# A change to a kernel

A Trainium2 kernel in Tile for eight cores. Each change is traced through the code before it is run; then its result is given, and at the end why.

## The inputs

From the reference program:

~~~python
kernel_name = 'mk_adaln_ffn_d1_seqx_r2_a36507'
~~~

The reference program's inputs, by name, type and shape, before any split over the cores:

~~~text
x: bfloat16 [4, 1024, 1024]
fside_BxSxS_0: bfloat16 [4, 1024, 1024]
cond_512: bfloat16 [4, 256]
L0_cond_w: bfloat16 [1024]
L0_cond_u: bfloat16 [1024]
L0_ffn_weight: bfloat16 [1024, 1024]
L0_ffn_bias: bfloat16 [1024]
~~~

## The kernel

This version passes the check below.

~~~python
from contextlib import ExitStack
from concourse import mybir, bass
from concourse.libnrt import PhysicalAddress, logical_to_physical_core_id, get_dma_mask_from_physical
from concourse.masks import make_identity
AF = mybir.ActivationFunctionType
OP = mybir.AluOpType
AX = mybir.AxisListType
ET = mybir.EngineType
BF = mybir.dt.bfloat16
F32 = mybir.dt.float32
CORES = ("core_a", "core_b", "hbm")
NB = 4
ORDER = """
c1 kca0 kcb0 eka0 cpe cw ekva0 c2 ce cs ekb0 c3 wred cu ekvb0 sl2
wsg id0a0 sd0a0 id0b0 c7 sd0b0 kc1 kc2 id10 sl0 c4 wd euk0 c6 in00 sd10
wpe0 c5 wpe1 sn00 wcp1 in10 aek2 ent sn10 wcp0 ek1 cde0 eukvo0 wbc euk1 ek2
ekm1 ekv1 cdo0 lne0 xb10 id01 eukve0 lno0 eukvo1 id11 sd01 rqe0 xb00 rqo0 sd11 cne0
eukve1 cno0 tabS nme0 nmo0 in01 sig3 ekv2 in11 a2a0 id02 sig0 sn01 cde1 sig1 id12
cdo1 g00 in02 kc3 sig2 g10 f0a0 tabE sn11 f0b0 lne1 sd02 lno1 in12 o00 rqe1
cne1 snd00 rqo1 sd12 cno1 nme1 xb12 aek3 f1a0 nmo1 a2a1 sn02 euk2 f1b0 xb01 o10
ek3 cde2 g01 snd10 id03 cdo2 lne2 g11 eukve2 rqe2 id13 f0a1 sn12 lno2 rqo2 xb11
f0b1 sd03 f1a1 sl3 eukvo2 o01 cne2 sd13 euk3 snd01 cno2 nme2 ekv3 nmo2 f1b1 o11
a2a2 cde3 xb13 cdo3 snd11 lne3 eukve3 in03 lno3 g02 xb02 in13 g12 rqe3 rqo3 xb03
f0a2 sn03 f0b2 eukvo3 sn13 o02 f1a2 snd02 cne3 cno3 nme3 nmo3 f1b2 a2a3 o12 snd12
g03 g13 wm f0xa3 f0xb3 f0ya3 o0x3 f0yb3 snd0x3 f1xa3 o0y3 f1xb3 snd0y3 f1ya3 o1x3 f1yb3
snd1x3 o1y3 snd1y3
""".split()
ENGINE = """
wred:S sl2:S wsg:V sl0:S c4:G wcp1:V wcp0:V eukvo0:G ekv1:V xb10:G eukve0:V eukvo1:V
xb00:G eukve1:G ekv2:G id02:V id12:G g00:V g10:G xb12:G xb01:G g01:V id03:V g11:V
eukve2:V id13:G xb11:G sl3:S eukvo2:G ekv3:G xb13:V eukve3:V g02:V xb02:G g12:V xb03:G
eukvo3:G g03:V g13:V
"""
EUK = 'dass'
INJ_DVE = '23'
K4 = True
XPE = ''
LATE = '123'
WARM = 12
PD = ''
Q2 = ''
E30 = 10686474581524.463
def input_shard_spec():
    return {
        "x": (None, CORES, None),
        "fside_BxSxS_0": (None, None, CORES),
        "L0_cond_w": (CORES,),
        "L0_cond_u": (CORES,),
        "L0_ffn_weight": (CORES, None),
    }
def kernel(tc, ins, outs):
    nc = tc.nc
    V, S, G, T, SP = nc.vector, nc.scalar, nc.gpsimd, nc.tensor, nc.sync
    x, kv, cond = ins["x"], ins["fside_BxSxS_0"], ins["cond_512"]
    w, u = ins["L0_cond_w"], ins["L0_cond_u"]
    wt, bias = ins["L0_ffn_weight"], ins["L0_ffn_bias"]
    out = outs[0]
    groups = [list(range(8))]
    with (
        tc.sbuf_pool(name="const", bufs=1) as cp,
        tc.sbuf_pool(name="work", bufs=2) as wp,
        tc.psum_pool(name="ptr", bufs=2) as ptr,
        tc.psum_pool(name="pu", bufs=2) as pu,
        tc.psum_pool(name="pf", bufs=2) as pf,
        tc.psum_pool(name="po", bufs=2) as po,
    ):
        wall = cp.tile([128, 8, 1024], BF, name="wall")
        arecv = [cp.tile([128, 8, 128], BF, name=f"arecv{b}") for b in range(NB)]
        quarters = {"2": Q2, "3": "01"}
        names = [
            [f"{h}{q}" for h in "01" for q in ("xy" if h in quarters.get(str(b), "") else " ")] for b in range(NB)
        ]
        names = [[nm.strip() for nm in ns] for ns in names]
        pieces = [
            [(512 * int(nm[0]) + 256 * (nm[1:] == "y"), 256 if nm[1:] else 512) for nm in ns] for ns in names
        ]
        orecv = [
            [cp.tile([128, 7, n], BF, name=f"orecv{b}_{lo}") for lo, n in pieces[b]] for b in range(NB)
        ]
        vts = [cp.tile([128, 2, n], BF, name=f"vt{i}") for i, n in enumerate((512, 512, 1024))]
        vt = [vts[0][:, :, :], vts[1][:, :, :], vts[2][:, :, 0:512], vts[2][:, :, 512:1024]]
        xt = [cp.tile([128, 8, 128], BF, name=f"xt{b}") for b in range(NB)]
        xrow = [cp.tile([128, 1024], BF, name=f"xrow{b}") for b in range(NB)]
        wsb = cp.tile([128, 1024], BF, name="wsb")
        condr = cp.tile([NB, 256], BF, name="condr")
        wu = cp.tile([128, 2], BF, name="wu")
        biasb = cp.tile([128, 1024], BF, name="biasb")
        def load_xrow(b):
            SP.dma_start(out=xrow[b][:], in_=x[b])
        with tc.manual_schedule(engines={ET.SP, ET.Activation}):
            for i, (lo, n) in enumerate(((0, 1), (1, 1), (2, 2))):
                SP.dma_start_transpose(out=vts[i][:], in_=kv[lo : lo + n].rearrange("b (m e) c -> (b m) (e c)", e=2))
            for b in range(NB):
                if str(b) not in XPE:
                    SP.dma_start_transpose(out=xt[b][:], in_=x[b])
            S.dma_start(out=condr[:], in_=cond[:, :])
            S.preload_act_table_set("natural_log_exp_and_others")
            S.dma_start(out=wu[:, 0:1], in_=w[:].rearrange("(c o) -> c o", o=1))
            S.dma_start(out=wu[:, 1:2], in_=u[:].rearrange("(c o) -> c o", o=1))
            S.dma_start(out=wsb[:], in_=wt[:, :])
            for b in map(int, XPE):
                load_xrow(b)
            SP.dma_start(out=biasb[:], in_=bias[:].rearrange("(o f) -> o f", o=1).broadcast_to([128, 1024]))
            for b in range(NB):
                if str(b) not in XPE + LATE:
                    load_xrow(b)
        pid = SP.partition_id()
        ident = cp.tile([128, 128], BF, name="ident")
        make_identity(nc, ident[:])
        def small(name, n=NB, p=128):
            return cp.tile([p, n], F32, name=name)
        ones, sums, sdiag = small("ones", 128, NB), small("sums", 1, NB), small("sdiag", NB, NB)
        tf, dec, dec2, fac, lnfac, cap, lnf, lna = (small(n) for n in ("tf", "dec", "dec2", "fac", "lnfac", "cap", "lnf", "lna"))
        half1, slackb, uf, eu, kcap, ew, e1, tiny, thirty, lnhalf, asum, al2 = (
            small(n, 1) for n in ("half1", "slackb", "uf", "eu", "kcap", "ew", "e1", "tiny", "thirty", "lnhalf", "asum", "al2")
        )
        diag = [cp.tile([128, 128], BF, name=f"diag{b}") for b in range(NB)]
        power = [ident, diag[0]] + [cp.tile([128, 128], BF, name=f"power{i}") for i in (2, 3) if K4]
        dec4 = small("dec4")
        sgn = cp.tile([128, 1024], BF, name="sgn")
        wdiag = cp.tile([128, 128], BF, name="wdiag")
        wmine = cp.tile([128, 1024], BF, name="wmine")
        dummy = cp.tile([128, 256], BF, name="dummy")
        xb = [[cp.tile([128, 512], F32, name=f"xb{b}{h}") for h in range(2)] for b in range(NB)]
        aek = {}
        for b in map(int, INJ_DVE):
            aek[b] = [cp.tile([128, 513], BF, name=f"aek{b}{e}") for e in range(2)]
            G.memset(aek[b][0][:, 512:513], 0.0)
            G.memset(aek[b][1][:, 0:1], 0.0)
        engine = {n: {"S": S, "V": V, "G": G}[e] for n, e in (p.split(":") for p in ENGINE.split())}
        st = [dict(v=vt[b]) for b in range(NB)]
        g = {}
        ops = {}
        with (
            tc.manual_schedule(engines={ET.Activation, ET.PE, ET.DVE, ET.Pool, ET.SP}),
            ExitStack() as stack,
        ):
            def ent():
                cc = g["cc"] = stack.enter_context(
                    tc.collective(
                        replica_groups=groups,
                        shared_outs=[wall[:]] + [t[:] for t in arecv] + [t[:] for ts in orecv for t in ts],
                        sems=1 + NB + sum(len(p) for p in pieces) + 3,
                    )
                )
                g["sw"], g["sa"], g["so"], g["loc"] = cc.sems[0], cc.sems[1 : 1 + NB], cc.sems[1 + NB : -3], cc.sems[-3:]
            sent = []
            def warm(n, pool=po, **kw):
                ps = pool.tile([128, 512], F32, **kw) if kw else pool.tile([128, 512], F32, name="pout")
                for _ in range(n):
                    T.matmul(ps[:, 0:256], dummy[:, 0:128], dummy[:], start=True, stop=True)
            def c1():
                V.tensor_reduce(sums[:], condr[:], AX.X, OP.add)
                V.tensor_scalar(sdiag[:], ident[0:NB, 0:NB], sums[:, 0:1], None, OP.mult)
            def cpe():
                g["pc"] = pu.tile([128, NB], F32, name="pc", tag="u")
                T.matmul(g["pc"][:], ones[:], sdiag[:], start=True, stop=True)
            def cw():
                S.activation(ew[:], wu[:, 0:1], AF.Exp)
                S.activation(e1[:], ew[:], AF.Exp, scale=-1.0, bias=lnhalf[:, 0:1])
            def c2():
                V.tensor_scalar(tf[:], g["pc"][:], -1.0, 80.0, OP.mult, OP.min)
            def ce():
                S.activation(tf[:], tf[:], AF.Exp)
            def c3():
                V.tensor_scalar(tf[:], tf[:], 1.0, None, OP.add)
                V.reciprocal(tf[:], tf[:])
                V.tensor_scalar(dec[:], tf[:], 1.0, e1[:, 0:1], OP.add, OP.mult)
                V.tensor_scalar(diag[0][:], ident[:], dec[:, 0:1], None, OP.mult)
                V.tensor_tensor(dec2[:], dec[:], dec[:], OP.mult)
                if K4:
                    V.tensor_scalar(power[2][:], ident[:], dec2[:, 0:1], None, OP.mult)
                    V.tensor_scalar(power[3][:], ident[:], dec2[:, 0:1], dec[:, 0:1], OP.mult, OP.mult)
                    V.tensor_tensor(dec4[:], dec2[:], dec2[:], OP.mult)
            def cs():
                V.tensor_copy(uf[:], wu[:, 1:2])
                V.tensor_scalar(slackb[:], uf[:], -1.0, 30.0, OP.mult, OP.add)
                V.tensor_scalar(kcap[:], slackb[:], 30.0, 88.0, OP.max, OP.min)
            def cu():
                S.activation(eu[:], uf[:], AF.Exp)
            def c4():
                eng = engine["c4"]
                eng.tensor_scalar(fac[:], tf[:], 0.2, 0.8, OP.mult, OP.add)
                eng.tensor_scalar(cap[:], fac[:], 1e8, None, OP.mult)
                for b in range(1, NB):
                    eng.tensor_scalar(diag[b][:], ident[:], dec[:, b : b + 1], None, OP.mult)
            def c7():
                S.activation(lnf[:], tf[:], AF.Ln, scale=0.5, bias=half1[:, 0:1])
            def c6():
                V.tensor_scalar(lna[:], lnf[:], ew[:, 0:1], None, OP.subtract)
            def c5():
                S.activation(lnfac[:], fac[:], AF.Ln)
            def wred():
                if engine["wred"] is S:
                    S.activation(wmine[:], wsb[:], AF.Abs, accum_out=asum[:, 0:1])
                else:
                    V.tensor_reduce(asum[:], wsb[:], AX.X, OP.add, apply_absolute_value=True)
            def wsg():
                engine["wsg"].tensor_scalar(sgn[:], wsb[:], 0.0, 0.5, OP.is_ge, OP.subtract)
            def wd():
                V.tensor_scalar(al2[:], asum[:], 2.0 / 1024.0, None, OP.mult)
                V.tensor_scalar(wdiag[:], ident[:], al2[:, 0:1], None, OP.mult)
            def wpe(h):
                g[h] = po.tile([128, 512], F32, name="pout")
                for i in range(4):
                    cb = h * 4 + i
                    T.matmul(g[h][:, i * 128 : (i + 1) * 128], sgn[:, cb * 128 : (cb + 1) * 128], wdiag[:], start=True, stop=True)
            def wcp(h):
                cols = slice(h * 512, (h + 1) * 512)
                if engine[f"wcp{h}"] is S:
                    S.activation(wmine[:, cols], g[h][:], AF.Copy)
                else:
                    V.tensor_copy(wmine[:, cols], g[h][:])
            def wbc():
                cc = g["cc"]
                inc = cc.remote_dma_broadcast_einops(wall[:], wmine[:], remote_sem=g["sw"], repeat="R p f -> S p R f")
                cc.wait_inc(g["sw"], inc, acquire=[wall[:]])
            def sig_t(b):
                pt = st[b]["sigt"] = ptr.tile([128, 8, 128], BF, name="pt")
                for j in range(8):
                    T.transpose(pt[:, j, :], xrow[b][:, j * 128 : (j + 1) * 128], ident[:])
            def sigmoid(b):
                S.activation(xt[b][:], st[b]["sigt"][:] if str(b) in XPE else xt[b][:], AF.Sigmoid)
            def kc0(h):
                kc = st[0][f"kc{h}"] = cp.tile([128, 2, 256], BF, name=f"kc0{h}")
                V.tensor_scalar(kc[:], vt[0][:, :, 256 * h : 256 * h + 256], 30.0, None, OP.min)
            def ek0(h):
                ek = st[0][f"ek{h}"] = cp.tile([128, 2, 256], BF, name=f"ek0{h}")
                S.activation(ek[:], st[0][f"kc{h}"][:], AF.Exp)
            def ekv0(h):
                if h == 0:
                    st[0]["ekv"] = wp.tile([128, 2, 512], BF, name="ekv")
                cols = slice(256 * h, 256 * h + 256)
                V.tensor_tensor(st[0]["ekv"][:, :, cols], st[0][f"ek{h}"][:], st[0]["v"][:, :, cols], OP.mult)
            def id00(h):
                ea, eb = st[0]["ek0"], st[0].get("ek1")
                up = st[0][f"ud0{h}"] = pu.tile([128, 512], F32, name="up", tag="u")
                cur = ea if h == 0 else eb
                T.matmul(up[:, 0:256], ident[:], cur[:, 0, :], start=True, stop=False)
                if h == 1:
                    T.matmul(up[:, 0:1], diag[0][:], ea[:, 1, 255:256], start=False, stop=False)
                T.matmul(up[:, 1:256], diag[0][:], cur[:, 1, 0:255], start=False, stop=True)
            def sd00(h):
                a2 = dec2[:, 0:1].broadcast_to([128, 256])
                if h == 0:
                    st[0]["rd0"] = wp.tile([128, 512], BF, name="rd0")
                res = st[0]["rd0"]
                cols = slice(256 * h, 256 * h + 256)
                V.tensor_tensor_scan(
                    res[:, cols], a2, st[0][f"ud0{h}"][:, 0:256], 0.0 if h == 0 else res[:, 255:256], OP.mult, OP.add
                )
            def id10():
                ea, eb = st[0]["ek0"], st[0]["ek1"]
                up = st[0]["ud1"] = pu.tile([128, 512], F32, name="up", tag="u")
                T.matmul(up[:, 0:256], ident[:], ea[:, 1, :], start=True, stop=False)
                T.matmul(up[:, 256:512], ident[:], eb[:, 1, :], start=False, stop=False)
                T.matmul(up[:, 0:255], diag[0][:], ea[:, 0, 1:256], start=False, stop=False)
                T.matmul(up[:, 255:511], diag[0][:], eb[:, 0, :], start=False, stop=True)
            def by4(t):
                return [t[:, r % 2, r // 2 :: 2] for r in range(4)]
            def mac(out_ap, i, src, start=False, stop=False):
                T.matmul(out_ap, power[i][:], src, start=start, stop=stop)
            def k4_id00(h):
                xs = by4(st[0][f"ek{h}"])
                up = st[0][f"ud0{h}"] = pu.tile([128, 512], F32, name="up", tag="u")
                mac(up[:, 0:128], 0, xs[0], start=True)
                if h == 1:
                    before = by4(st[0]["ek0"])
                    for i in (1, 2, 3):
                        mac(up[:, 0:1], i, before[4 - i][:, 127:128])
                for i in (1, 2, 3):
                    mac(up[:, 1:128], i, xs[4 - i][:, 0:127], stop=i == 3)
            def k4_sd00(h):
                if h == 0:
                    st[0]["rd0"] = wp.tile([128, 512], BF, name="rd0")
                res = st[0]["rd0"]
                V.tensor_tensor_scan(
                    res[:, 128 * h : 128 * h + 128],
                    dec4[:, 0:1].broadcast_to([128, 128]),
                    st[0][f"ud0{h}"][:, 0:128],
                    0.0 if h == 0 else res[:, 127:128],
                    OP.mult,
                    OP.add,
                )
            def k4_id10():
                xa, xc = by4(st[0]["ek0"]), by4(st[0]["ek1"])
                up = st[0]["ud1"] = pu.tile([128, 512], F32, name="up", tag="u")
                mac(up[:, 0:128], 0, xa[3], start=True)
                mac(up[:, 128:256], 0, xc[3])
                for i in (1, 2, 3):
                    mac(up[:, 0:127], i, xa[i - 1][:, 1:128])
                    mac(up[:, 127:255], i, xc[i - 1], stop=i == 3)
            def k4_inject(back):
                xs = by4(st[0]["ekv"])
                up = st[0][f"un{back}"] = pu.tile([128, 512], F32, name="up", tag="u")
                mac(up[:, 0:256], 0, xs[3 if back else 0], start=True)
                for i in (1, 2, 3):
                    if back:
                        mac(up[:, 0:255], i, xs[i - 1][:, 1:256], stop=i == 3)
                    else:
                        mac(up[:, 1:256], i, xs[4 - i][:, 0:255], stop=i == 3)
            def k4_scan(nm, back):
                res = st[0][f"r{nm}{back}"] = wp.tile([128, 512], BF, name=f"r{nm}{back}")
                step = -1 if back else 1
                V.tensor_tensor_scan(
                    res[:, 0:256][:, ::step],
                    dec4[:, 0:1].broadcast_to([128, 256]),
                    st[0][f"u{nm}{back}"][:, 0:256][:, ::step],
                    0.0,
                    OP.mult,
                    OP.add,
                )
            def k4_combine(nm, e):
                ctr = st[0]["euk"][:, e, :] if nm == "d" else st[0][f"eukv{e}"][:]
                ps = st[0][f"c{nm}{e}"] = pf.tile([128, 512], F32, name="ps", tag="f")
                mac(ps[:], 0, ctr, start=True)
                for r in (e, e + 2):
                    o = ps[:, r // 2 :: 2]
                    for i in (1, 2):
                        if nm == "n":
                            mac(o, abs(r - i), by4(st[0]["ekv"])[i])
                        else:
                            mac(o[:, 0:128], abs(r - i), by4(st[0]["ek0"])[i])
                            mac(o[:, 128:256], abs(r - i), by4(st[0]["ek1"])[i])
                    mac(o, r, st[0][f"r{nm}0"][:, 0:256])
                    mac(o, 3 - r, st[0][f"r{nm}1"][:, 0:256], stop=r == e + 2)
            def front_kc(b):
                st[b]["kc"] = wp.tile([128, 2, 512], BF, name="kc")
                V.tensor_scalar(st[b]["kc"][:], st[b]["v"][:], kcap[:, 0:1] if EUK[b] == "a" else 30.0, None, OP.min)
            def front_ek(b):
                st[b]["ek"] = st[b]["E"] = wp.tile([128, 2, 512], BF, name="E")
                S.activation(st[b]["ek"][:], st[b]["kc"][:], AF.Exp)
            def front_ekm(b):
                st[b]["ek"] = wp.tile([128, 2, 512], BF, name="ekm", bufs=1)
                V.tensor_scalar(st[b]["ek"][:], st[b]["E"][:], E30, None, OP.min)
            def front_aek(b):
                S.activation(aek[b][0][:, 0:512], st[b]["kc"][:, 0, :], AF.Exp, bias=lna[:, b : b + 1])
                S.activation(aek[b][1][:, 1:513], st[b]["kc"][:, 1, :], AF.Exp, bias=lna[:, b : b + 1])
            def front_ekv(b):
                st[b]["ekv"] = wp.tile([128, 2, 512], BF, name="ekv")
                engine[f"ekv{b}"].tensor_tensor(st[b]["ekv"][:], st[b]["ek"][:], st[b]["v"][:], OP.mult)
            def front_sl(b):
                st[b]["sl"] = wp.tile([128, 2, 512], F32, name="slack", bufs=2)
                if engine[f"sl{b}"] is V:
                    V.tensor_scalar(st[b]["sl"][:], st[b]["v"][:], uf[:, 0:1], 30.0, OP.add, OP.min)
                else:
                    S.activation(st[b]["sl"][:], st[b]["v"][:], AF.Relu, scale=-1.0, bias=slackb[:, 0:1])
            def front_euk(b):
                st[b]["euk"] = wp.tile([128, 2, 512], BF, name="euk")
                if EUK[b] == "a":
                    V.tensor_scalar(st[b]["euk"][:], st[b]["E"][:], eu[:, 0:1], E30, OP.mult, OP.min)
                elif engine[f"sl{b}"] is V:
                    S.activation(st[b]["euk"][:], st[b]["sl"][:], AF.Exp)
                else:
                    S.activation(st[b]["euk"][:], st[b]["sl"][:], AF.Exp, scale=-1.0, bias=thirty[:, 0:1])
            def front_eukv(b, e):
                st[b][f"eukv{e}"] = wp.tile([128, 512], BF, name=f"eukv{e}")
                engine[f"eukv{'eo'[e]}{b}"].tensor_tensor(st[b][f"eukv{e}"][:], st[b]["euk"][:, e, :], st[b]["v"][:, e, :], OP.mult)
            SRC = {"d": "ek", "n": "ekv"}
            def inject(b, nm, back):
                if b == 0 and (nm == "d" or K4):
                    return (k4_id10() if K4 else id10()) if nm == "d" else k4_inject(back)
                d, src = diag[b][:], st[b][SRC[nm]]
                if nm == "d" and b in aek:
                    up = st[b][f"u{nm}{back}"] = wp.tile([128, 512], BF, name=f"ub{back}")
                    eng = engine[f"id{back}{b}"]
                    if back:
                        eng.tensor_tensor(up[:], src[:, 1, :], aek[b][0][:, 1:513], OP.add)
                    else:
                        eng.tensor_tensor(up[:], src[:, 0, :], aek[b][1][:, 0:512], OP.add)
                    return
                up = pu.tile([128, 512], F32, name="up", tag="u")
                if not back:
                    T.matmul(up[:], ident[:], src[:, 0, :], start=True, stop=False)
                    T.matmul(up[:, 1:512], d, src[:, 1, 0:511], start=False, stop=True)
                else:
                    T.matmul(up[:], ident[:], src[:, 1, :], start=True, stop=False)
                    T.matmul(up[:, 0:511], d, src[:, 0, 1:512], start=False, stop=True)
                st[b][f"u{nm}{back}"] = up
            def scan(b, nm, back):
                if b == 0 and K4:
                    return k4_scan(nm, back)
                a2 = dec2[:, b : b + 1].broadcast_to([128, 512])
                up = st[b][f"u{nm}{back}"]
                res = wp.tile([128, 512], BF, name=f"r{nm}{back}")
                if not back:
                    V.tensor_tensor_scan(res[:], a2, up[:], 0.0, OP.mult, OP.add)
                else:
                    V.tensor_tensor_scan(res[:, ::-1], a2, up[:, ::-1], 0.0, OP.mult, OP.add)
                st[b][f"r{nm}{back}"] = res
            def combine(b, nm, e):
                if b == 0 and K4:
                    return k4_combine(nm, e)
                d = diag[b][:]
                ctr = st[b]["euk"][:, e, :] if nm == "d" else st[b][f"eukv{e}"][:]
                fe, bo = st[b][f"r{nm}0"], st[b][f"r{nm}1"]
                onto = nm == "d" and str(b) in PD
                if onto:
                    ps = st[b][f"pd{e}"]
                else:
                    ps = pf.tile([128, 512], F32, name="ps", tag="f")
                    T.matmul(ps[:], ident[:], ctr, start=True, stop=False)
                T.matmul(ps[:], d if e else ident[:], fe[:], start=False, stop=False, skip_group_check=onto)
                T.matmul(ps[:], ident[:] if e else d, bo[:], start=False, stop=True, skip_group_check=onto)
                st[b][f"c{nm}{e}"] = ps
            def centre(b, e):
                ps = st[b][f"pd{e}"] = pf.tile([128, 512], F32, name="ps", tag="f")
                src = st[b]["sl"][:, e, :]
                if engine[f"sl{b}"] is V:
                    S.activation(ps[:], src, AF.Exp)
                else:
                    S.activation(ps[:], src, AF.Exp, scale=-1.0, bias=thirty[:, 0:1])
            def ln(b, e):
                st[b][f"ln{e}"] = wp.tile([128, 512], F32, name=f"ln{e}", bufs=1)
                S.activation(st[b][f"ln{e}"][:], st[b][f"cd{e}"][:], AF.Ln, bias=tiny[:, 0:1])
            def rq(b, e):
                st[b][f"rq{e}"] = wp.tile([128, 512], BF, name=f"rq{e}")
                S.activation(st[b][f"rq{e}"][:], st[b][f"ln{e}"][:], AF.Exp, scale=-1.0, bias=lnfac[:, b : b + 1])
            def num(b, e):
                if "at" not in st[b]:
                    st[b]["at"] = wp.tile([128, 8, 128], BF, name="at")
                atv = st[b]["at"][:].rearrange("c s q -> c (s q)").rearrange("c (m e) -> c e m", e=2)
                V.scalar_tensor_tensor(atv[:, e, :], st[b][f"rq{e}"][:], cap[:, b : b + 1], st[b][f"cn{e}"][:], OP.min, OP.mult)
            def a2a(b):
                cc, sa = g["cc"], g["sa"]
                inc = cc.remote_dma_broadcast_einops(arecv[b][:], st[b]["at"][:], remote_sem=sa[b], rearrange="R p S q -> S p R q")
                cc.wait_inc(sa[b], inc, acquire=[arecv[b][:]])
                if b == 0:
                    for c in map(int, LATE):
                        G.memset(xrow[c][0:1, 0:1], 0.0)
                        load_xrow(c)
            def xbias(b, h):
                cols = slice(h * 512, (h + 1) * 512)
                engine[f"xb{h}{b}"].tensor_tensor(xb[b][h][:], xrow[b][:, cols], biasb[:, cols], OP.add)
            def gate(b, h):
                st[b][f"am{h}"] = wp.tile([128, 4, 128], BF, name=f"am{h}")
                blk = slice(4 * h, 4 * h + 4)
                engine[f"g{h}{b}"].tensor_tensor(st[b][f"am{h}"][:], arecv[b][:, blk, :], xt[b][:, blk, :], OP.mult)
            def ffn(b, i, part):
                lo, n = pieces[b][i]
                if part == 0:
                    st[b][f"po{i}"] = po.tile([128, 512], F32, name="pout")
                for r in range(4 * part, 4 * part + 4):
                    T.matmul(
                        st[b][f"po{i}"][:, 0:n],
                        st[b][f"am{part}"][:, r % 4, :],
                        wall[:, lo // 128 : (lo + n) // 128, r * 128 : (r + 1) * 128],
                        start=r == 0,
                        stop=r == 7,
                    )
            def ffn_out(b, i):
                lo, n = pieces[b][i]
                h, c = lo // 512, lo % 512
                ob = st[b][f"ob{i}"] = cp.tile([128, n], BF, name=f"ob{b}_{i}")
                V.tensor_tensor(ob[:], st[b][f"po{i}"][:, 0:n], xb[b][h][:, c : c + n], OP.add)
            def send(b, i):
                lo, n = pieces[b][i]
                cc, so, loc = g["cc"], g["so"], g["loc"]
                k = len(sent)
                sem, ob, dst_t = so[sum(len(p) for p in pieces[:b]) + i], st[b][f"ob{i}"], orecv[b][i]
                for arm in tc.SwitchCoreId([ET.Pool], n=128):
                    rank = arm.logical % 8
                    base = arm.logical - rank
                    node = arm.node_id_4
                    if rank == 0:
                        inc = 0
                        for r in range(1, 8):
                            src = logical_to_physical_core_id(base + r, node)
                            inc += bin(get_dma_mask_from_physical(src, arm.pa.phys)).count("1")
                        cc.wait_entry_barrier(synchronizes=[])
                        cc.wait_inc(sem, inc, acquire=[dst_t[:]])
                    else:
                        dst = PhysicalAddress.from_phys(logical_to_physical_core_id(base, node), node_id=node)
                        mask = get_dma_mask_from_physical(arm.pa.phys, dst.phys)
                        if k >= 3:
                            settle(k - 3, mask)
                        cc.remote_dma(
                            dst_t[:, rank - 1, :],
                            ob[:],
                            remote_sem=sem,
                            pid=dst.pnc,
                            routing_id=dst.rid,
                            dma_engine_mask=mask,
                            local_sem=loc[k % 3],
                        )
                sent.append(ob)
                ov = out[b].rearrange("(r q) o -> q r o", q=128)[:, :, lo : lo + n]
                with tc.If(pid == 0):
                    SP.dma_start(out=ov[:, 0, :], in_=ob[:])
                    SP.dma_start(out=ov[:, 1:8, :], in_=dst_t[:])
            def settle(k, mask):
                g["cc"].wait_inc(g["loc"][k % 3], bin(mask).count("1"), block_collective=True)
            def settle_all():
                for arm in tc.SwitchCoreId([ET.Pool], n=128):
                    rank = arm.logical % 8
                    if rank:
                        dst = PhysicalAddress.from_phys(
                            logical_to_physical_core_id(arm.logical - rank, arm.node_id_4), node_id=arm.node_id_4
                        )
                        mask = get_dma_mask_from_physical(arm.pa.phys, dst.phys)
                        for k in range(len(sent) - 3, len(sent)):
                            settle(k, mask)
            for f in (c1, cpe, cw, c2, ce, c3, cs, cu, c4, c5, c6, c7, wred, wsg, wd, wbc, ent):
                ops[f.__name__] = f
            ops["wm"] = lambda: warm(WARM, pu, name="up", tag="u")
            ops["tabS"] = lambda: S.preload_act_table_set("sigmoid_and_others")
            ops["tabE"] = lambda: S.preload_act_table_set("natural_log_exp_and_others")
            def add(name, f, *args):
                ops[name] = lambda: f(*args)
            for h in range(2):
                add(f"wpe{h}", wpe, h)
                add(f"wcp{h}", wcp, h)
                for nm, f in (("kc", kc0), ("ek", ek0), ("ekv", ekv0), ("id0", k4_id00 if K4 else id00), ("sd0", k4_sd00 if K4 else sd00)):
                    add(f"{nm}{'ab'[h]}0", f, h)
            for b in range(NB):
                for nm, f in (
                    ("kc", front_kc), ("ek", front_ek), ("ekv", front_ekv),
                    ("ekm", front_ekm), ("aek", front_aek), ("sl", front_sl), ("euk", front_euk), ("X", sig_t), ("sig", sigmoid), ("a2a", a2a),
                ):
                    add(f"{nm}{b}", f, b)
                for h in range(2):
                    e = "eo"[h]
                    for nm in "dn":
                        add(f"i{nm}{h}{b}", inject, b, nm, h)
                        add(f"s{nm}{h}{b}", scan, b, nm, h)
                        add(f"c{nm}{e}{b}", combine, b, nm, h)
                    for nm, f in (("eukv", front_eukv), ("ln", ln), ("rq", rq), ("nm", num)):
                        add(f"{nm}{e}{b}", f, b, h)
                    for nm, f in (("g", gate), ("xb", xbias)):
                        add(f"{nm}{h}{b}", f, b, h)
                    add(f"pd{e}{b}", centre, b, h)
                for i, nm in enumerate(names[b]):
                    add(f"o{nm}{b}", ffn_out, b, i)
                    add(f"snd{nm}{b}", send, b, i)
                    add(f"f{nm}a{b}", ffn, b, i, 0)
                    add(f"f{nm}b{b}", ffn, b, i, 1)
            V.memset(dummy[:], 0.0)
            V.memset(lnhalf[:], -0.6931471805599453)
            V.memset(tiny[:], 1e-19)
            V.memset(half1[:], 0.5)
            V.memset(thirty[:], 30.0)
            V.memset(ones[:], 1.0)
            warm(14)
            for name in ORDER:
                ops[name]()
            settle_all()
~~~

## The check

Each version is built for the chip and then run in the instruction-level simulator with its race detector on. The run must end, and the outputs must be finite and agree with the reference within bounds. A version can fail by a data race, a semaphore race, a deadlock, NaN or inf, wrong values, a read of memory that it has not written, or a refusal by the build. The simulator fills memory that was never written with NaN and refuses most reads of bytes that still belong to an earlier tile. Tile gives a tile its slot at its first write; tiles of one tag take their slots in the order in which the code first writes them, while other ready work may be reordered; a deadlock over slots is found when the kernel is built.

## Change 1, to the kernel above

~~~diff
--- before.py
+++ after.py
@@ -11,24 +11,24 @@
 CORES = ("core_a", "core_b", "hbm")
 NB = 4
 ORDER = """
-c1 kca0 kcb0 eka0 cpe cw ekva0 c2 ce cs ekb0 c3 wred cu ekvb0 sl2
-wsg id0a0 sd0a0 id0b0 c7 sd0b0 kc1 kc2 id10 sl0 c4 wd euk0 c6 in00 sd10
-wpe0 c5 wpe1 sn00 wcp1 in10 aek2 ent sn10 wcp0 ek1 cde0 eukvo0 wbc euk1 ek2
-ekm1 ekv1 cdo0 lne0 xb10 id01 eukve0 lno0 eukvo1 id11 sd01 rqe0 xb00 rqo0 sd11 cne0
-eukve1 cno0 tabS nme0 nmo0 in01 sig3 ekv2 in11 a2a0 id02 sig0 sn01 cde1 sig1 id12
-cdo1 g00 in02 kc3 sig2 g10 f0a0 tabE sn11 f0b0 lne1 sd02 lno1 in12 o00 rqe1
-cne1 snd00 rqo1 sd12 cno1 nme1 xb12 aek3 f1a0 nmo1 a2a1 sn02 euk2 f1b0 xb01 o10
-ek3 cde2 g01 snd10 id03 cdo2 lne2 g11 eukve2 rqe2 id13 f0a1 sn12 lno2 rqo2 xb11
-f0b1 sd03 f1a1 sl3 eukvo2 o01 cne2 sd13 euk3 snd01 cno2 nme2 ekv3 nmo2 f1b1 o11
-a2a2 cde3 xb13 cdo3 snd11 lne3 eukve3 in03 lno3 g02 xb02 in13 g12 rqe3 rqo3 xb03
-f0a2 sn03 f0b2 eukvo3 sn13 o02 f1a2 snd02 cne3 cno3 nme3 nmo3 f1b2 a2a3 o12 snd12
-g03 g13 wm f0xa3 f0xb3 f0ya3 o0x3 f0yb3 snd0x3 f1xa3 o0y3 f1xb3 snd0y3 f1ya3 o1x3 f1yb3
-snd1x3 o1y3 snd1y3
+c1 kca0 kcb0 eka0 cpe cw ekva0 c2 ce cs ekb0 c3 cu wred wsg c7
+wd id0a0 ekvb0 sd0a0 id0b0 sl2 sl0 wpe1 id10 sd0b0 euk0 c4 kc1 wpe0 wcp1 sd10
+wcp0 kc2 in00 ek1 c6 eukve0 sn00 cde0 ek2 kc3 ent ekm1 ekv1 lne0 in10 eukvo0
+wbc euk1 id01 euk2 ekv2 sn10 c5 eukvo1 cdo0 sd01 rqe0 id11 xb10 aek2 sd11 cne0
+eukvo2 lno0 nme0 in01 rqo0 cno0 sn01 eukve2 tabS xb00 nmo0 in11 id02 sn11 cde1 sig0
+a2a0 cdo1 sig3 sd02 id12 sig1 in02 g00 sd12 in12 sig2 g10 f0a0 eukve1 tabE sn02
+f0b0 lne1 rqe1 o00 xb11 f1a0 lno1 sn12 snd00 cne1 rqo1 xb03 cno1 nme1 aek3 nmo1
+f1b0 xb01 a2a1 o10 ek3 cde2 ekv3 snd10 cdo2 lne2 id03 g01 rqe2 sd03 cne2 g11
+lno2 rqo2 id13 f0a1 xb13 f0b1 sd13 xb02 cno2 o01 snd01 f1a1 nme2 nmo2 f1b1 a2a2
+sl3 in03 xb12 pde3 o11 in13 euk3 snd11 cde3 g02 lne3 g12 rqe3 sn03 f0a2 pdo3
+f0b2 eukve3 sn13 cdo3 eukvo3 o02 cne3 lno3 snd02 cno3 rqo3 nme3 f1xa2 nmo3 f1ya2 a2a3
+f1xb2 f1yb2 o1x2 g03 snd1x2 g13 o1y2 wm f0xa3 f0xb3 snd1y2 f0ya3 o0x3 f0yb3 snd0x3 f1xa3
+o0y3 f1ya3 snd0y3 f1xb3 f1yb3 o1x3 o1y3 snd1x3 snd1y3
 """.split()
 ENGINE = """
-wred:S sl2:S wsg:V sl0:S c4:G wcp1:V wcp0:V eukvo0:G ekv1:V xb10:G eukve0:V eukvo1:V
-xb00:G eukve1:G ekv2:G id02:V id12:G g00:V g10:G xb12:G xb01:G g01:V id03:V g11:V
-eukve2:V id13:G xb11:G sl3:S eukvo2:G ekv3:G xb13:V eukve3:V g02:V xb02:G g12:V xb03:G
+wred:S wsg:V sl2:V sl0:S c4:G wcp1:S wcp0:S eukve0:G ekv1:V eukvo0:G ekv2:V eukvo1:G
+xb10:G eukvo2:G eukve2:G xb00:G id02:G id12:G g00:V g10:G eukve1:V xb11:G xb03:G xb01:G
+ekv3:V id03:V g01:V g11:G id13:V xb13:G xb02:G sl3:V xb12:G g02:V g12:G eukve3:G
 eukvo3:G g03:V g13:V
 """
 EUK = 'dass'
@@ -36,9 +36,9 @@
 K4 = True
 XPE = ''
 LATE = '123'
-WARM = 12
-PD = ''
-Q2 = ''
+WARM = 4
+PD = '3'
+Q2 = '1'
 E30 = 10686474581524.463
 def input_shard_spec():
     return {
~~~

### Trace

1. The diff, hunk by hunk.
 - `ORDER`: the issue order of every engine changes. New names are `pde3`, `pdo3`, `f1xa2`, `f1ya2`, `f1xb2`, `f1yb2`, `o1x2`, `o1y2`, `snd1x2` and `snd1y2`. This touches tags u, f, pout and all `wp` tags.
 - `ENGINE`: `wcp0`, `wcp1` go to ScalarE; `sl2`, `sl3` to VectorE; `eukve0`, `id02`, `eukve2`, `eukve3`, `xb13` and others to GpSimd; `ekv2` stays there, and `eukve1` goes to VectorE.
 - `WARM` 12 to 4: fewer dummy matmuls.
 - `PD = '3'`: `centre` seeds the f banks of batch 3 from ScalarE.
 - `Q2 = '1'`: batch 2's second half is split into two 256-column pieces.

2. Names and engines. `names[2]` becomes `0`, `1x`, `1y`, and `pieces[2]` becomes (0,512), (512,256), (768,256). The loops register `f1xa2` through `snd1y2`, and `add(f"pd{e}{b}", centre, b, h)` registers `pde3` and `pdo3`. Each `engine[...]` lookup (`sl0/2/3`, `ekv1-3`, eight `eukv`, eight `xb`, eight `g`, `id02/12/03/13`) has an entry. GpSimd's elementwise operations read only SBUF: `vt`, `euk`, `arecv`, `xt`, `aek`, `xrow` and others such as `biasb`. The PSUM readers `wcp` and `num` stay on ScalarE and VectorE.

3. Space and semaphores. The three `orecv2` tiles hold 7*(512+256+256) columns, the same as before, and `ob` likewise. Semaphores become 1+4+11+3 = 19 instead of 18, and `cc.sems[1 + NB : -3]` then has 11 entries. `send` indexes 0..10, with batch 3 starting at 2+2+3 = 7. No two pieces share one.

4. Local semaphores. There are 11 sends in order 00, 10, 01, 11, 02, 1x2, 1y2, 0x3, 0y3, 1x3, 1y3. Send 3 runs `settle(0)` before reusing `loc[0]`, send 10 runs `settle(7)` before reusing `loc[1]`, and `settle_all` takes 8, 9, 10. Each use is settled before the next on that semaphore.

5. Does `PD` accumulate or overwrite? `centre` writes 512 fp32 columns by `S.activation(ps[:], ...)`; `combine` then issues matmuls with `start=False`. The Trainium skill says ScalarE writes neither set nor clear the written-bits, and a matmul without `first_mm` adds where a bit is set. Tag f goes cde2, cdo2, cne2, cno2, pde3, pdo3, cne3, cno3. The earlier tiles in both banks began with `T.matmul(ps[:], ident[:], ctr, start=True...)` over 128 partitions and 512 columns, so every bit is set. Each tile owns a whole bank, so nothing clears it between. Both `onto` matmuls add to the seed exp(min(v+u,30)), which is what the replaced identity matmul supplied. The fp32 write into PSUM is legal.

6. Tag f order. `pde3` needs `nme2`, and `pdo3` needs `nmo2`; both stand earlier. `cne3` needs `lne3` and `cno3` needs `lno3`, also earlier. For batch 0, `lne0` precedes `cne0`, `lno0` precedes `cno0`, and `nme0`/`nmo0` precede `cde1`/`cdo1`. ScalarE's `pde3, euk3, lne3, rqe3, pdo3` has no loop: `cde3` needs only `pde3` and the scans.

7. Can `euk2` block ScalarE for ever? Tag `euk` has two slots, and `euk2` needs `euk0` released, whose reader `cdo0` now comes later in `ORDER`. TensorE reaches `cdo0` after `in10` and `id01`. `in10` needs `sd10`; `id01` needs `ekm1`, `diag[1]` from `c4` and `sn00`. ScalarE's contributions to these (`c7`, `euk0`, `ek1` and others before them) precede `euk2` on its own queue. The other readers are `cde0`, ahead of `in10` on TensorE, and `eukve0` and `eukvo0`, which precede `wbc` on GpSimd. So `cdo0` runs and the slot frees.

8. Can `ekv2` block GpSimd? It needs `ekv0` released, and `k4_combine` reads that in `cne0` and `cno0`, both later. `cne0` needs `lne0`, `eukve0` (earlier on GpSimd), `sn00` and `sn10`. `cno0` needs `eukvo0` (earlier), `lno0`, and TensorE past `id11` and `in01`. `in01` needs `ekv1` on VectorE and `sd01`; `id11` needs `sn10`. `lno0` follows `euk2, c5, rqe0, aek2` on ScalarE; `c5` needs `fac` from `c4`, earlier on GpSimd, and `aek2` needs `kc2` and `lna`. None needs a GpSimd instruction after `ekv2`, so it is a stall and not a cycle.

9. Other `wp` slots.
 - `eukv0` is written in order 0, 2, 1, 3: `eukve1` needs `cne0`, and `eukve3` needs `cne1` or `cne2`, all earlier.
 - `eukvo2` needs `cno0`, which `ekv2` already awaited.
 - `kc3` needs only `ek1`; `ek3` needs `ekm1` and `euk1`.
 - `sl3` takes the slot of `sl0`, read by `euk0`.
 - `ln`, with one buffer each, has `rqe0` before `lne1` and `rqo2` before `lno3`.
 - `ekv3` needs `in01` and `in11`. All but `cno0` are earlier.

10. Tag u. Order: pc, id0a0, id0b0, id10, in00, in10, id01, id11, in01, in11, in02, in12, in03, in13, wm. The readers two places back (`c2`, `sd0a0`, `sd0b0`, `sd10`, `sn00`, `sn10`, `sd01`, `sd11`, `sn01`, `sn11`, `sn02`, `sn12`, `sn03`) each come before the writer that needs the slot.

11. Tag pout. `f1xa2` needs `o11`, `f1ya2` needs `o02`, `f0xa3` needs `o1x2`, `f0ya3` needs `o1y2`, `f1xa3` needs `o0x3`, `f1ya3` needs `o0y3`. Each stands earlier, and two open groups occupy separate banks.

12. Data readiness. `xb10` and `xb00` read `xrow[0]` and `biasb`, loaded at the start; `xb11`, `xb03`, `xb01` and later ones follow `a2a0`, which issues the late loads. Every `xb` precedes its `o`. `wcp1`, `wcp0` precede `wbc`, after `ent`. `c6` precedes `aek2`; `cs` precedes `sl2`. Between `tabS` and `tabE` ScalarE has only the four sigmoids, so no exponential meets the wrong table.

13. Cross-core waits. On rank 0, `snd00` stands before `a2a1`, and peers' `snd00` needs only `wbc` and `a2a0`. `snd11` follows `a2a2`, and `snd02` needs `a2a2`. No peer awaits something rank 0 issues after its own wait.

14. Weighing. No fault follows from the printed lines. The riskiest new access is the accumulation onto ScalarE's seed in the f banks; it closes through the full-bank `start=True` matmul of the earlier tile there. Next come the early `ekv2` and `euk2`, which stall without a cycle. A pass is expected.

Verdict before the run: it passes the check (chance of passing: 86 in 100).

### Result

The version deadlocked.

~~~text
concourse.bass_interp.DeadlockException: Deadlock detected!
Tile ekv_385 (needed by I-386, InstTensorTensor from kernel.py::341) is waiting for a slot of tag 'ekv' (without tag= or offset=, a tile's tag is its name) of pool 'work' (bufs=2); all of that tag's slots are held by ekv_252, ekv_365.
Tile up_410 (needed by I-411, InstMatmult from kernel.py::377) is waiting for a slot of tag 'u' of pool 'pu' (bufs=2); all of that tag's slots are held by up_369, up_380.
Tile eukv1_428 (needed by I-429, InstTensorTensor from kernel.py::358) is waiting for a slot of tag 'eukv1' (without tag= or offset=, a tile's tag is its name) of pool 'work' (bufs=2); all of that tag's slots are held by eukv1_374, eukv1_390.
If the tiles on a line above must be live at the same time, raise bufs= for their tag or give some of them another tag.
Core 0, ins I-388, InstTensorScalarPtr from kernel.py::305 deadlocked waiting for instruction I-386, InstTensorTensor from kernel.py::341 to start in instruction I-388
Core 0, ins I-407, InstTensorScalarPtr from kernel.py::387 deadlocked waiting for instruction I-388, InstTensorScalarPtr from kernel.py::305 to start in instruction I-407
Core 0, ins I-412, InstMatmult from kernel.py::378 deadlocked waiting for instruction I-411, InstMatmult from kernel.py::377 to start in instruction I-412
Core 0, ins I-417, InstTensorScalarPtr from kernel.py::389 deadlocked waiting for instruction I-411, InstMatmult from kernel.py::377 to complete in instruction I-417
Core 0, ins I-417, InstTensorScalarPtr from kernel.py::389 deadlocked waiting for instruction I-412, InstMatmult from kernel.py::378 to complete in instruction I-417
Core 0, ins I-417, InstTensorScalarPtr from kernel.py::389 deadlocked waiting for instruction I-407, InstTensorScalarPtr from kernel.py::387 to start in instruction I-417
Core 0, ins I-419, InstMatmult from kernel.py::262 deadlocked waiting for instruction I-412, InstMatmult from kernel.py::378 to start in instruction I-419
[cut]
~~~

## Trying a fix

The message, cut at its end, shows `ekv_385` waiting for a slot held by `ekv_252` and `ekv_365`. By write order these are likely batches 2, 0 and 1. The changed `ENGINE` says `ekv2:V`, so I-386 is on VectorE, not GpSimd as steps 1 and 8 assumed. I-388, the scan `sn10`, stands behind it. Batch 0's slot frees only after `cne0` and `cno0`, and both read the result of `sn10`. That is a cycle. The waits of `up_410` (`id11`) and `eukv1_428` (`eukvo2`) follow from it. `ekv2:V` together with `ekv2` before `sn10` set it off. A repair must issue `ekv2` behind `sn10` or on another engine. Placing it after `nmo0`, which reads the result of `cno0`, keeps the chosen engine and still precedes `in02`.

~~~diff
--- before.py
+++ after.py
@@ -15,6 +15,6 @@
 wd id0a0 ekvb0 sd0a0 id0b0 sl2 sl0 wpe1 id10 sd0b0 euk0 c4 kc1 wpe0 wcp1 sd10
 wcp0 kc2 in00 ek1 c6 eukve0 sn00 cde0 ek2 kc3 ent ekm1 ekv1 lne0 in10 eukvo0
-wbc euk1 id01 euk2 ekv2 sn10 c5 eukvo1 cdo0 sd01 rqe0 id11 xb10 aek2 sd11 cne0
-eukvo2 lno0 nme0 in01 rqo0 cno0 sn01 eukve2 tabS xb00 nmo0 in11 id02 sn11 cde1 sig0
+wbc euk1 id01 euk2 sn10 c5 eukvo1 cdo0 sd01 rqe0 id11 xb10 aek2 sd11 cne0
+eukvo2 lno0 nme0 in01 rqo0 cno0 sn01 eukve2 tabS xb00 nmo0 ekv2 in11 id02 sn11 cde1 sig0
 a2a0 cdo1 sig3 sd02 id12 sig1 in02 g00 sd12 in12 sig2 g10 f0a0 eukve1 tabE sn02
 f0b0 lne1 rqe1 o00 xb11 f1a0 lno1 sn12 snd00 cne1 rqo1 xb03 cno1 nme1 aek3 nmo1
~~~

VectorE now runs `sn10`, `sd01`, `sd11`, `nme0`, `sn01` and `nmo0` before `ekv2`, so every reader of batch 0's tile is done or can run. No instruction before `in02` reads the moved result, and `ekv3` still follows it for the tag's order. Slot counts and space are unchanged. `eukvo2` waits for `cno0`, which needs nothing later on GpSimd. What is left is a fault the deadlock hid, most likely in batch 3's seeded banks or the 11 sends. Chance of passing: 88 in 100.

The patched version passed the check.

The pass confirms the slot cycle and that no second fault stopped the check; the version was not run on a chip. The patch cures the fault, keeps `ekv2:V`, and gives up only `ekv2`'s early place. "A repair must issue `ekv2` behind `sn10` or on another engine" is wrong: a third `ekv` buffer would also break this cycle by the code. Behind `sn10` alone is too early, since `cno0` follows `in01`, whose u slot waits for `sd01`.

## Why change 1 failed

The rule comes from the message and the check's slot statement: where the issue order is fixed, as in this kernel's `tc.manual_schedule` block, a write blocked on a slot holds later work of its engine, so nothing that the slot's last readers need may stand behind that write there. Before the change `ENGINE` had `ekv2:G`, and `ORDER` had `ekv2` after `cno0`. Either kept the wait off the scans in front of `cne0` and `cno0`.

On a chip. The build stops while the instructions are being ordered, so no program exists and nothing reaches a chip.

The trace in hindsight. Step 1 went wrong with "`ekv2` stays there" (on GpSimd). The changed line reads `eukvo0:G ekv2:V eukvo1:G`, while the removed line had `ekv2:G`; the engine moved.

Step 8 inherited this, asking "Can `ekv2` block GpSimd?". It had already listed `sn10` as a need of `cne0`. On VectorE `sn10` is the very next instruction, so reading the new `ENGINE` string would have closed the cycle on paper.

Step 9's "`cno0`, which `ekv2` already awaited" does not settle `eukvo2`, since `eukvo2` is on GpSimd and `ekv2` is not. Step 10 checked that readers precede writers in `ORDER` but not whether `sn10` could start. Step 14's "No fault follows from the printed lines" is false, and its "stall without a cycle" falls with step 8 as far as `ekv2` goes; for `euk2` it holds, and the patched version left `euk2` where the change had put it. The counts in steps 3 and 4 hold on recount: 2+2+3+4 = 11 pieces and 19 semaphores.

To carry over. When an issue order and an engine table change together, read each moved operation's new engine from the new table. For every tile that must wait for a slot, then check that nothing the slot's last readers need, directly or through their own queues, stands behind that write on the same engine.
